# A change to a kernel

A Trainium2 kernel in raw Bass. Each change is traced through the code before it is run; then its result is given, and at the end why.

## The inputs

From the reference program:

~~~python
kernel_name = 'mk_hybrid_d1_jaxref_r4_8c7cec'
~~~

The reference program's inputs, by name, type and shape:

~~~text
L0_attn_a_x: float32 [4, 1024, 256]
L0_attn_a_Wd_q_w: float32 [256, 128]
L0_attn_a_Wd_q_b: float32 [128]
L0_attn_a_Wu_q_w: float32 [128, 256]
L0_attn_a_Wu_q_b: float32 [256]
L0_attn_a_Wq_r_w: float32 [128, 256]
L0_attn_a_Wq_r_b: float32 [256]
L0_attn_a_Wk_r_w: float32 [256, 256]
L0_attn_a_Wk_r_b: float32 [256]
L0_attn_a_Wd_kv_w: float32 [256, 128]
L0_attn_a_Wd_kv_b: float32 [128]
L0_attn_a_Wu_k_w: float32 [128, 256]
L0_attn_a_Wu_k_b: float32 [256]
L0_attn_a_Wu_v_w: float32 [128, 256]
L0_attn_a_Wu_v_b: float32 [256]
L0_attn_a_Wo_w: float32 [256, 256]
L0_attn_a_Wo_b: float32 [256]
L0_attn_b_W_x: float32 [256, 256]
L0_attn_b_W_z: float32 [256, 256]
L0_attn_b_W_params: float32 [96, 256]
L0_attn_b_conv_w: float32 [256, 1, 4]
L0_attn_b_W_dt: float32 [256, 64]
L0_attn_b_b_dt: float32 [256]
L0_attn_b_A_log: float32 [256, 16]
L0_attn_b_D_param: float32 [256]
L0_attn_b_W_out: float32 [256, 256]
L0_ffn_W_fc: float32 [1024, 256]
L0_ffn_W_proj: float32 [256, 1024]
~~~

## The kernel

This version passes the check below. Parts that the changes do not touch are left out, as marked.

~~~python
import numpy as np
from contextlib import ExitStack
import concourse.bass as bass
from concourse import mybir
F32 = mybir.dt.float32
BF16 = mybir.dt.bfloat16
I32 = mybir.dt.int32
ALU = mybir.AluOpType
ACT = mybir.ActivationFunctionType
AX_X = mybir.AxisListType.X
P = 128
B, S, D = 4, 1024, 256
T = B * S
TW = 512
NT = T // TW
TPB = S // TW
DC = D // P
# ... lines 18 to 20 left out
G = 4
NG = H // G
QT = S // P
FF = 4 * D
FC = FF // P
R = 64
NS = 16
TAPS = 4
EPS = 1e-5
SOFTMAX_SCALE = 1.0 / float(np.sqrt(np.float32(H + LAT + LAT)))
Q_PARTS = (0, 0, 1, 1, 0, 2)
K_PARTS = (0, 1, 0, 1, 2, 0)
SROWS = len(Q_PARTS) * HD
MROWS = SROWS + 3
# ... lines 35 to 61 left out
        self.nc, self.ctx = nc, ctx
    def sb(self, name, shape, dt=F32):
        return self.ctx.enter_context(self.nc.sbuf_tensor(name, shape, dt))
    def bank(self, name):
        return self.ctx.enter_context(self.nc.psum_tensor(name, [P, TW], F32))
    def sem(self, name):
        return self.ctx.enter_context(self.nc.semaphore(name))
def project(nc, io, xT, vT, split_scr, q_stack, k_stack):
    CHUNKS = 2 * DC
    with ExitStack() as ctx:
# ... lines 72 to 89 left out
        xn = m.sb("xn", [P, 2, DC, TW])
# ... lines 91 to 102 left out
        mean_ready, centred, squared = m.sem("mean_ready"), m.sem("centred"), m.sem("squared")
        var_ready, rs_guess, rs_step, normed = m.sem("var_ready"), m.sem("rs_guess"), m.sem("rs_step"), m.sem("normed")
        proj_ready, latent_kept, rotated = m.sem("proj_ready"), m.sem("latent_kept"), m.sem("rotated")
        summed, high_kept, mid_kept = m.sem("summed"), m.sem("high_kept"), m.sem("mid_kept")
# ... lines 107 to 119 left out
        UNITS = 16
# ... lines 121 to 167 left out
        def _(pe):
# ... lines 169 to 171 left out
            def turn(b, half):
                t = b * 2 + half
                pe.wait_ge(x_in[half], b * 16 + 16)
                for c in range(DC):
                    pe.wait_ge(x_kept, t * DC + c + 1)
                    for j in range(TW // P):
                        mm = nc.tensor.transpose(tr_bank[c][:, j * P:(j + 1) * P],
                                                 xin[:, half, j, c * P:(c + 1) * P], ident[:])
                    mm.then_inc(transposed, 1)
            def mean(b, half):
# ... lines 182 to 184 left out
                for c in range(DC):
                    mm = nc.tensor.matmul(mean_bank[:], mean_w[:], xT[:, c, bass.ds(t * TW, TW)],
                                          start=(c == 0), stop=(c == DC - 1))
                mm.then_inc(mean_ready, 1)
            def var(b, half):
                t = b * 2 + half
                pe.wait_ge(squared, t * DC + DC)
                pe.wait_ge(rs_step, t * 3 + 1)
                for c in range(DC):
                    mm = nc.tensor.matmul(var_bank[:], mean_w[:], sq[:, c], start=(c == 0), stop=(c == DC - 1))
                mm.then_inc(var_ready, 1)
            def project_unit(t, half, u):
# ... lines 197 to 207 left out
                bank = proj[u % 4]
                if u < 2:
                    products = [(bank[:], (wdq, wdkv)[u][:, k], xn[:, half, k]) for k in range(DC)]
                elif u >= 14:
                    for j in range(2):
                        tok = slice((2 * (u - 14) + j) * P, (2 * (u - 14) + j + 1) * P)
                        mm = nc.tensor.matmul(bank[:, j * D:(j + 1) * D], ct[:, 1, tok], wv[:], start=True, stop=True)
# ... lines 215 to 224 left out
                for k, (to, w, x) in enumerate(products):
                    mm = nc.tensor.matmul(to, w, x, start=(k == 0), stop=(k == len(products) - 1))
# ... lines 227 to 298 left out
        def _(dve):
# ... lines 300 to 325 left out
            def rotate(t, half, u):
                side, c = 1 - u % 2, u // 2
                n = t * 12 + 3 * u + 2
                bias = bcol[:, 2 + 6 * side + 3 * c:5 + 6 * side + 3 * c]
# ... lines 330 to 389 left out
def attend(nc, io, vT, split_scr, q_stack, k_stack, o_scr):
    NGT = B * NG
    UNITS = G * QT * 2
# ... lines 393 to 396 left out
    with ExitStack() as ctx:
# ... lines 398 to 410 left out
        score_bank = [m.ctx.enter_context(nc.psum_tensor(f"score_bank{i}", [P, 2, TW], F32)) for i in range(2)]
# ... lines 412 to 465 left out
        def _(pool):
# ... lines 467 to 477 left out
            def split(g, h):
# ... lines 479 to 502 left out
        def _(pe):
# ... lines 504 to 514 left out
            def scores(g, r, s, pair):
                pe.wait_ge(probs_ready, g * 2 * STEPS + 2 * s + pair + 1)
                qh, kt = s // QT, s % QT
                for j in (2 * pair, 2 * pair + 1):
                    mm = nc.tensor.matmul(score_bank[pair][:, j % 2], ks[r][0:MROWS, j, kt * P:(kt + 1) * P],
# ... lines 520 to 547 left out
            def pv(g, r, s):
# ... lines 549 to 554 left out
                for j in range(G):
                    mm = nc.tensor.matmul(o_bank[32 * j:32 * j + 32, :], vg[r][:, kt, j], probs[:, s % 2, j],
# ... lines 557 to 559 left out
            for n in range(HU):
# ... lines 561 to 563 left out
                for kh in range(2):
                    mm = nc.tensor.matmul(score_bank[n % 2][:, kh], qs[0][0:SROWS, half, j, qt * P:(qt + 1) * P],
# ... lines 566 to 575 left out
        def _(act):
            act.sem_inc(probs_ready, 2)
            def body(g, r, it, with_next):
                for s in range(STEPS):
                    act.wait_ge(pv_done, g * STEPS + (3 * STEPS + s - 1))
                    for pair in range(2):
                        act.wait_ge(scores_ready, g * 2 * STEPS + 2 * s + pair + 2)
                        nc.scalar.activation(probs[:, s % 2, 2 * pair:2 * pair + 2], score_bank[pair][:], ACT.Exp,
                                             scale=SOFTMAX_SCALE).then_inc(probs_ready, 1)
# ... lines 585 to 636 left out
class Norm:
# ... lines 638 to 643 left out
        self.set, self.mean_ready, self.centred, self.squared, self.var_ready, self.guessed, self.stepped, self.normed = (
            m.sem(n + tag) for n in ("norm_set", "mean_ready", "centred", "squared", "var_ready", "guessed",
                                     "stepped", "normed"))
# ... lines 647 to 665 left out
    def mean(self, nc, pe, t, at=None):
        pe.wait_ge(self.centred, t * DC + DC)
        for c in range(DC):
            mm = nc.tensor.matmul(self.mean_bank[:], self.mean_w[:], self.tile(c, t, at), start=(c == 0), stop=(c == DC - 1))
        mm.then_inc(self.mean_ready, 1)
    def centre(self, nc, dve, t, at=None):
# ... lines 672 to 681 left out
    def var(self, nc, pe, t):
        pe.wait_ge(self.squared, t * DC + DC)
        pe.wait_ge(self.stepped, t * 3 + 1)
        for c in range(DC):
            mm = nc.tensor.matmul(self.var_bank[:], self.mean_w[:], self.sq[:, c], start=(c == 0), stop=(c == DC - 1))
        mm.then_inc(self.var_ready, 1)
# ... lines 688 to 706 left out
def merge_heads(nc, io, xT, o_scr, recip_scr, xn, more_loads):
    with ExitStack() as ctx:
# ... lines 709 to 723 left out
        recips_ready, spread, divided, out_ready, x_new = (m.sem(n) for n in ("recips_ready", "spread", "divided", "out_ready", "mh_x_new"))
# ... lines 725 to 751 left out
        def _(pe):
            pe.wait_ge(consts_in, 48)
            pe.wait_ge(by_head_in, 16)
            def tile(b, half):
# ... lines 756 to 763 left out
                for c in range(DC):
                    pe.wait_ge(x_new, t * DC + c + 1)
                    for k in range(DC):
                        mm = nc.tensor.matmul(out_bank[c][:], wo[:, k, c * P:(c + 1) * P], o_n[:, half, k],
# ... lines 768 to 811 left out
def feed_weights(m, io, tag):
    wfc, wpr, xn = m.sb("wfc" + tag, [P, DC, FF]), m.sb("wpr" + tag, [P, FC, D]), m.sb("xn" + tag, [P, DC, T])
    return wfc, wpr, xn, [(wfc[:], io["W_fcT"].rearrange("(c p) f -> p c f", p=P)),
                          (wpr[:], io["W_projT"].rearrange("(f p) d -> p f d", p=P))]
def feed_forward(nc, io, xT, tag, given=None, out=None, xn_scan=None, more_loads=()):
    BANKS = 4
    MEAN, VAR, TURN = 2, 5, (5, 7)
    with ExitStack() as ctx:
        m = Mem(nc, ctx)
        wfc, wpr, xn, loads = given or feed_weights(m, io, tag)
# ... lines 822 to 832 left out
        y_bank = [m.bank(f"y_bank{c}" + tag) for c in range(DC)]
        turn_bank = norm.mean_bank
        more_in = m.sem("more_in" + tag)
        weights_in, hid_ready, relu_ready, hid_kept, y_ready, fired, x_new = (
            m.sem(n + tag) for n in ("weights_in", "hid_ready", "relu_ready", "hid_kept", "y_ready", "fired", "x_new"))
# ... lines 838 to 851 left out
        def _(sp):
# ... lines 853 to 859 left out
            if out is not None:
# ... lines 861 to 865 left out
                sp.wait_ge(sent, 16 * NT + 16)
# ... lines 867 to 870 left out
        def _(pe):
# ... lines 872 to 878 left out
            def project(t, f):
                pe.wait_ge(hid_kept, t * FC + f + 1 + BANKS)
                for c in range(DC):
                    if f == 0:
                        pe.wait_ge(x_new, t * DC + c + 1)
                    mm = nc.tensor.matmul(y_bank[c][:], wpr[:, f, c * P:(c + 1) * P], hid[:, f],
                                          start=(f == 0), stop=(f == FC - 1))
                    if f == FC - 1:
                        mm.then_inc(y_ready, 1)
            def turn(t, pair):
                pe.wait_ge(x_new, t * DC + 2 * DC)
                pe.wait_ge(x_kept, t * 2 + pair + 1)
                for j in range(2):
                    for c in range(DC):
                        mm = nc.tensor.transpose(turn_bank[:, (j * DC + c) * P:(j * DC + c + 1) * P],
                                                 made[:, c, (2 * pair + j) * P:(2 * pair + j + 1) * P], ident[:])
                mm.then_inc(turned, 1)
            def tile(t, with_last, with_next):
                pe.wait_ge(norm.normed, t * DC + 2 * DC)
                for f in range(FC):
                    pe.wait_ge(hid_kept, t * FC + f + 1)
                    for c in range(DC):
                        mm = nc.tensor.matmul(hid_bank[f % BANKS][:], wfc[:, c, f * P:(f + 1) * P],
                                              xn[:, c, bass.ds(t * TW, TW)], start=(c == 0), stop=(c == DC - 1))
                    mm.then_inc(hid_ready, 1)
# ... lines 904 to 911 left out
                    if f in TURN and with_last:
                        if with_next:
                            pe.wait_ge(norm.centred, t * DC + 3 * DC)
# ... lines 915 to 926 left out
        def _(act):
# ... lines 928 to 933 left out
            def keep_turned(t, pair):
                act.wait_ge(sent, t * 16 + 16)
                act.wait_ge(turned, t * 2 + pair + 1)
                nc.scalar.activation(x_out[:, 2 * pair:2 * pair + 2], turn_bank[:].rearrange("p (j d) -> p j d", j=2),
                                     ACT.Copy).then_inc(x_kept, 1)
            def tile(t, with_last, with_next):
                for f in range(FC):
                    act.wait_ge(hid_ready, t * FC + f + 1)
                    act.wait_ge(hid_kept, t * FC + f + BANKS - 1)
                    nc.scalar.activation(relu[:, f % 2], hid_bank[f % BANKS][:], ACT.Relu).then_inc(relu_ready, 1)
# ... lines 944 to 957 left out
        def _(dve):
            norm.start_dve(nc, dve)
            dve.sem_inc(hid_kept, BANKS)
            dve.sem_inc(x_new, DC)
# ... lines 962 to 964 left out
            def tile(t, with_last, with_next):
                for f in range(FC):
                    dve.wait_ge(relu_ready, t * FC + f + 1)
                    nc.vector.scalar_tensor_tensor(hid[:, f], hid_bank[f % BANKS][:], 0.0, relu[:, f % 2],
                                                   ALU.max, ALU.mult).then_inc(hid_kept, 1)
# ... lines 970 to 974 left out
                if for_scan:
                    norm.centre(nc, dve, NT + 1, 1)
                n = t * DC * LIF_STEPS
                for k in range(LIF_STEPS):
                    for c in range(DC):
                        if k == 0:
                            dve.wait_ge(y_ready, t * DC + c + 1)
                            nc.vector.tensor_scalar(count[:, c], y_bank[c][:], THETA[0], None, ALU.is_gt)\
                                .then_inc(fired, 1)
                        else:
                            dve.wait_ge(fired, n + DC * (k - 1) + c + 1)
                            nc.vector.scalar_tensor_tensor(count[:, c], y_bank[c][:], THETA[k], count[:, c],
                                                           ALU.is_gt, ALU.add).then_inc(fired, 1)
                if with_last:
                    dve.wait_ge(turned, t * 2)
                for c in range(DC):
                    dve.wait_ge(fired, n + DC * (LIF_STEPS - 1) + c + 1)
                    x = xT[:, c, bass.ds(t * TW, TW)]
                    nc.vector.scalar_tensor_tensor(x if out is None else made[:, c], count[:, c], 1.0 / LIF_STEPS, x,
                                                   ALU.mult, ALU.add).then_inc(x_new, 1)
                if for_scan:
                    norm.finish(nc, dve, NT + 1, lambda c, t: scan_tokens(c, 1))
            def scan_tokens(c, h):
                return xn_scan[:, c, TAPS - 1 + h * TW:TAPS - 1 + (h + 1) * TW]
            tiles(dve, tile)
def scan_weights(m, io):
    w = {n: m.sb(n + "_s", shape) for n, shape in (
        ("wx", [P, DC, D]), ("wz", [P, DC, D]), ("wout", [P, DC, D]), ("wpar", [P, DC, R + 2 * NS]), ("wdt", [R, D]),
        ("wtap", [P, TAPS, DC, D]), ("b_dt", [P, DC]), ("d_par", [P, DC]), ("ident", [P, P]), ("decay", [P, 6, DC, NS]))}
    loads = [(to, io[n].rearrange("(c p) n -> p c n", p=P)) for to, n in
             ((w["wx"][:], "W_xT"), (w["wz"][:], "W_zT"), (w["wout"][:], "W_outT"), (w["wpar"][:], "W_paramsT"),
              (w["decay"][:, 0], "A_log"))]
    loads += [(w["wdt"][:], io["W_dtT"]), (w["b_dt"][:], io["b_dt"]), (w["d_par"][:], io["D_param"]),
              (w["ident"][:], io["ident"])]
    loads += [(w["wtap"][:, :, c, :], io["conv"].partition_broadcast(P)) for c in range(DC)]
# ... lines 1010 to 1017 stand in the diff
            "wx", "wz", "wout", "wtap", "wpar", "wdt", "b_dt", "d_par", "ident"))
        decay = w["decay"]
        neg_a, a_col, is_small, not_small, a_den, a_rec = (decay[:, i] for i in range(6))
        d_diag = m.sb("d_diag", [P, DC, P])
        rec_diag = m.sb("rec_diag", [P, DC * NS, P])
        ones, minus_ones = m.sb("ones_s", [P, 1]), m.sb("minus_ones_s", [P, 1])
        mean_w, eps_col = m.sb("mean_w_s", [P, P]), m.sb("eps_col_s", [P, 1])
        small_any = m.sb("small_any", [P, 1])
        small_int = m.sb("small_int", [1, 1], I32)
        state = m.sb("state", [P, DC, NS])
        par = m.sb("par", [R + 2 * NS, TW])
        e_part, relu_part, log_part, one_part = (m.sb(n, [P, DC, TW]) for n in (
            "e_part", "relu_part", "log_part", "one_part"))
        dt, u, sz = (m.sb(n, [P, 2, DC, TW]) for n in ("dt", "u", "sz"))
# ... lines 1032 to 1056 stand in the diff
        def x_of(t, c):
            return xT[:, c, t * TW:(t + 1) * TW]
# ... lines 1059 to 1064 stand in the diff
                sp.wait_ge(par_kept, t + 1)
                sp.dma_start(bc_scr[t], par[R:R + 2 * NS]).then_inc(bc_out_done, 16)
            bc_out(0)
            for t in range(NT):
                sp.wait_ge(bc_out_done, 16 * (t + 1))
                for n in range(NS):
                    g = t * NS + n
# ... lines 1072 to 1078 stand in the diff
        def _(pool):
            nc.gpsimd.memset(mean_w[:], 1.0 / D).then_inc(consts_set, 1)
            nc.gpsimd.memset(eps_col[:], EPS).then_inc(consts_set, 1)
            nc.gpsimd.memset(xn[:, :, 0:TAPS - 1], 0.0).then_inc(consts_set, 1)
            nc.gpsimd.memset(ones[:], 1.0).then_inc(consts_set, 1)
            nc.gpsimd.memset(minus_ones[:], -1.0).then_inc(consts_set, 1)
            pool.wait_ge(decay_set, 6)
            nc.gpsimd.tensor_tensor(rec_diag[:], ident[:].unsqueeze(1).to_broadcast([P, DC * NS, P]),
                                    a_rec.rearrange("p f n -> p (f n)").unsqueeze(2).to_broadcast([P, DC * NS, P]),
                                    ALU.mult).then_inc(diag_set, 1)
            def make_input(g):
                t = g // NS
                pool.wait_ge(bc_in[g % BC], 16 * (g // BC) + 16)
# ... lines 1092 to 1112 stand in the diff
                for k, (to, x) in enumerate(pairs):
                    mm = nc.tensor.matmul(bank, to, x, start=(k == 0), stop=(k == len(pairs) - 1))
                mm.then_inc(done, 1)
            def mean(t):
                pe.wait_ge(soft_made, DC * t)
# ... lines 1118 to 1175 stand in the diff
                            nc.tensor.matmul(y_bank[k][:], d_diag[:, k], u[:, t % 2, k], start=False, stop=False)
# ... lines 1177 to 1226 stand in the diff
        def _(act):
            def square(t):
                k = t - TPB
                for c in range(DC):
                    act.wait_ge(centred, DC * k + c + 1)
                    if k:
                        act.wait_ge(var_ready, k)
                    nc.scalar.activation(sq[:, c], xc[:, c], ACT.Square).then_inc(squared, 1)
            def guess(t):
                k = t - TPB
                act.wait_ge(var_ready, k + 1)
                if k:
                    act.wait_ge(stepped, 3 * k)
                nc.scalar.activation(log_var[:], w1[:], ACT.Ln, bias=eps_col[:]).then_inc(guessed, 1)
                act.wait_ge(guessed, 2 * k + 1)
                nc.scalar.activation(guess_rs[:], log_var[:], ACT.Exp, scale=-0.5).then_inc(guessed, 1)
            def keep_par(t):
                act.wait_ge(par_made, t + 1)
                if t:
# ... lines 1246 to 1283 stand in the diff
                    if n == 0:
# ... lines 1285 to 1346 stand in the diff
            keep_state(UNITS - 1)
        @block.vector
        def _(dve):
            def centre(t):
                k = t - TPB
                dve.wait_ge(mean_ready, k + 1)
                if k:
                    dve.wait_ge(squared, DC * k)
                for c in range(DC):
                    nc.vector.tensor_tensor(xc[:, c], x_of(t, c), w0[:], ALU.subtract).then_inc(centred, 1)
            def finish(t):
                k = t - TPB
                dve.wait_ge(guessed, 2 * k + 2)
                nc.vector.scalar_tensor_tensor(w1[:], w1[:], EPS, guess_rs[:], ALU.add, ALU.mult).then_inc(stepped, 1)
                dve.wait_ge(stepped, 3 * k + 1)
                nc.vector.scalar_tensor_tensor(w1[:], w1[:], -0.5, guess_rs[:], ALU.mult, ALU.mult).then_inc(stepped, 1)
                dve.wait_ge(stepped, 3 * k + 2)
                nc.vector.scalar_tensor_tensor(w1[:], w1[:], 1.5, guess_rs[:], ALU.add, ALU.mult).then_inc(stepped, 1)
                dve.wait_ge(stepped, 3 * k + 3)
                dve.wait_ge(u_made, DC * t)
# ... lines 1367 to 1382 stand in the diff
                if t:
                    dve.wait_ge(out_made, DC * t)
                for f in range(DC):
                    nc.vector.tensor_tensor(gy[:, f], y_bank[f][:], sz[:, t % 2, f], ALU.mult).then_inc(gated, 1)
            def add(t, c, bank):
                dve.wait_ge(out_made, DC * t + c + 1)
# ... lines 1389 to 1395 stand in the diff
                    if DC * g + f:
                        dve.wait_ge(scaled, DC * g + f)
                    nc.vector.scalar_tensor_tensor(small_part[:], dt[:, t % 2, f], is_small[:, f, n:n + 1], x,
                                                   ALU.mult, ALU.mult)
                    dve.drain()
                    nc.vector.scalar_tensor_tensor(x, a, 1.0, x, ALU.subtract, ALU.mult)
                    dve.drain()
                    nc.vector.tensor_tensor(x, x, small_part[:], ALU.add).then_inc(scaled, 1)
                else:
# ... lines 1405 to 1416 stand in the diff
                nc.vector.tensor_scalar(d_diag[:, c], ident[:], d_par[:, c:c + 1], None, ALU.mult).then_inc(taps_set, 1)
            dve.wait_ge(exp_a, 1)
            nc.vector.tensor_scalar(a_col, a_den, -1.0, None, ALU.mult).then_inc(decay_set, 1)
            dve.wait_ge(decay_set, 1)
            nc.vector.tensor_scalar(is_small, a_den, 1e-8, None, ALU.is_lt).then_inc(decay_set, 1)
            dve.wait_ge(decay_set, 2)
            nc.vector.tensor_scalar(not_small, is_small, -1.0, 1.0, ALU.mult, ALU.add).then_inc(decay_set, 1)
            dve.wait_ge(decay_set, 3)
            nc.vector.scalar_tensor_tensor(a_den, a_col, 1e-10, not_small, ALU.add, ALU.mult).then_inc(decay_set, 1)
            dve.wait_ge(decay_set, 4)
            nc.vector.tensor_tensor(a_den, a_den, is_small, ALU.add).then_inc(decay_set, 1)
            dve.wait_ge(decay_set, 5)
            nc.vector.reciprocal(a_rec, a_den).then_inc(decay_set, 1)
            nc.vector.tensor_copy(neg_a, is_small).then_inc(decay_set, 1)
# ... lines 1431 to 1439 stand in the diff
                scale(0, 0, with_small)
                for t in range(NT):
                    more, norm_more = t + 1 < NT, t + 2 < NT
# ... lines 1443 to 1466 stand in the diff
                tiles(False)
            gate(NT - 1)
            add(NT - 1, 0, w0)
            add(NT - 1, 1, w1)
def lay_out(v):
    a = {k: np.asarray(x) for k, x in v.items()}
    def pairs_swapped(w):
        return w.reshape(*w.shape[:-1], D // 2, 2)[..., ::-1].reshape(w.shape)
    def cols(w):
        return w.reshape(DC, P).T
    at, mb = (lambda n: a["L0_attn_a_" + n]), (lambda n: a["L0_attn_b_" + n])
    q = [cols(x) for x in (at("Wq_r_b"), pairs_swapped(at("Wq_r_b")), at("Wu_q_b"))]
    k = [cols(x) for x in (at("Wk_r_b"), pairs_swapped(at("Wk_r_b")), at("Wu_k_b"))]
    bcol = np.stack([at("Wd_q_b"), at("Wd_kv_b")] + [x[:, c] for side in (q, k) for c in range(DC) for x in side], 1)
    theta = np.float32(10000.0) ** (np.float32(-2.0) * np.arange(D // 2, dtype=np.float32)) / np.float32(D // 2)
    angle = np.arange(S, dtype=np.float32)[:, None] * theta.astype(np.float32)[None, :]
    cos, sin = np.cos(angle), np.sin(angle)
    out = {
        "x": at("x"), "ident": np.eye(P, dtype=np.float32),
        "cos": np.repeat(cos.T, 2, axis=0), "sin": np.stack([-sin.T, sin.T], 1).reshape(D, S),
        "Wd_q": at("Wd_q_w"), "Wd_kv": at("Wd_kv_w"), "Wu_q": at("Wu_q_w"), "Wq_r": at("Wq_r_w"),
        "Wq_r_swap": pairs_swapped(at("Wq_r_w")), "Wu_k": at("Wu_k_w"), "Wk_r": at("Wk_r_w"),
        "Wk_r_swap": pairs_swapped(at("Wk_r_w")), "Wu_v": at("Wu_v_w"),
        "bv": np.broadcast_to(at("Wu_v_b"), (P, D)), "bcol_attn": bcol,
        "Wo": at("Wo_w"), "bo": cols(at("Wo_b")),
# ... lines 1492 to 1494 left out
        "W_outT": mb("W_out").T, "conv": mb("conv_w").reshape(D, TAPS).T, "b_dt": cols(mb("b_dt")),
# ... lines 1496 to 1498 left out
def program(nc, io, out):
# ... lines 1500 to 1502 left out
    bc_scr = nc.dram_tensor("bc_scr", (NT, 2 * NS, TW), F32, kind="Internal").ap()
    with ExitStack() as ctx:
        xT = ctx.enter_context(nc.sbuf_tensor("xT", [P, DC, T], F32))
        with ExitStack() as first:
            vT = first.enter_context(nc.sbuf_tensor("vT", [P, B * NG, QT, G * HD], F32))
# ... lines 1508 to 1521 left out
def kernel(**inputs):
# ... lines 1523 to 1526 left out
    io = {name[3:-5]: nc.dram_tensor(name, a.shape, mybir.dt.from_np(a.dtype), kind="ExternalInput").ap()
# ... lines 1528 to 1531 left out
~~~

## The check

Each version is built for the chip and then run in the instruction-level simulator with its race detector on. The run must end, and the outputs must be finite and agree with the reference within bounds. A version can fail by a data race, a semaphore race, a deadlock, NaN or inf, wrong values, a read of memory that it has not written, or a refusal by the build. The simulator fills memory that was never written with NaN and refuses most reads of bytes that still belong to an earlier tile. The race detector takes semaphore waits and drains, with what follows from them, as order. Queue order serves between TensorE's matmuls and transposes, except in the row-tile case below; on another engine it does not order a compute instruction's write after an earlier compute instruction's read, whatever the distance. It also counts as data races, when nothing orders them, two engines on one PSUM bank and 32-partition quadrant, reads included; two matmuls from different row tiles of one tiling mode into one bank and quadrant; and two Pool instructions in which different Q7 cores both read or both write the same 16 partitions, the cores being counted from each operand's start partition. A wait on an engine's compute instruction covers its earlier compute instructions. Most reads of SBUF or PSUM bytes last written under another tensor's name are refused, padding included.

## Change 1, to the kernel above

~~~diff
--- before.py
+++ after.py
@@ -1010,8 +1010,12 @@
     return w, loads
 def scan(nc, io, xT, xn, w, bc_scr):
     RING = 6
+    OUTS = 5
+    AHEAD = 3
+    LAG = 3
     BC = 6
     D_UNIT = 8
+    ON_DVE = (3, 5)
     with ExitStack() as ctx:
         m = Mem(nc, ctx)
         wx, wz, wout, wtap, wpar, wdt, b_dt, d_par, ident = (w[n] for n in (
@@ -1032,25 +1036,27 @@
         gy = m.sb("gy", [P, DC, TW])
         bc = m.sb("bc", [P, BC, 2, TW])
         ring = m.sb("ring", [P, RING, DC, TW])
+        outs = m.sb("outs", [P, OUTS, DC, TW])
         small_part = m.sb("small_part", [P, TW])
         xc, sq = m.sb("xc_s", [P, DC, TW]), m.sb("sq_s", [P, DC, TW])
         log_var, guess_rs = m.sb("log_var", [P, TW]), m.sb("guess_rs", [P, TW])
-        a_bank = [[m.bank(f"a_bank{i}{f}") for f in range(DC)] for i in range(2)]
+        a_bank = [m.ctx.enter_context(nc.psum_tensor(f"a_bank{i}", [P, DC, TW], F32)) for i in range(2)]
         y_bank = [m.bank(f"ys_bank{f}") for f in range(DC)]
         w0, w1 = m.bank("work0"), m.bank("work1")
         (exp_a, decay_set, small_summed, consts_set, taps_set, diag_set, bc_out_done) = (m.sem(n + "_s") for n in (
             "exp_a", "decay_set", "small_summed", "consts_set", "taps_set", "diag_set", "bc_out_done"))
         (mean_ready, centred, squared, var_ready, guessed, stepped, normed) = (m.sem(n + "_s") for n in (
             "mean_ready", "centred", "squared", "var_ready", "guessed", "stepped", "normed"))
-        (par_made, par_kept, u_made, u_kept, dt_made, split, soft_made, soft_step, z_made, z_kept) = (
+        (par_made, par_kept, u_made, u_kept, dt_made, split, soft_made, soft_step, z_made, z_kept, one_made, less_one) = (
             m.sem(n + "_s") for n in ("par_made", "par_kept", "u_made", "u_kept", "dt_made", "split", "soft_made",
-                                      "soft_step", "z_made", "z_kept"))
-        (decays, inputs, scaled, scanned, state_kept, weighted, summed, gated, out_made, x_new) = (
-            m.sem(n + "_s") for n in ("decays", "inputs", "scaled", "scanned", "state_kept", "weighted", "summed",
-                                      "gated", "out_made", "x_new"))
+                                      "soft_step", "z_made", "z_kept", "one_made", "less_one"))
+        (decays, inputs, scaled, scanned, state_kept, weighted, dve_weighted, summed, gated, out_made, x_new) = (
+            m.sem(n + "_s") for n in ("decays", "inputs", "scaled", "scanned", "state_kept", "weighted", "dve_weighted",
+                                      "summed", "gated", "out_made", "x_new"))
         bc_in = [m.sem(f"bc_in{i}") for i in range(BC)]
         block = ctx.enter_context(nc.Block())
         UNITS = NT * NS
+        SPLIT = 8
         def at(t, start=0):
             first = TAPS - 1 + t % TPB * TW - start
             return slice(first, first + TW)
@@ -1059,6 +1065,11 @@
         def states_before(g):
             t, n = g // NS, g % NS
             return (t + 1) // TPB * NS + (n if t % TPB == 0 else 0)
+        def on_dve(g):
+            return g % NS in ON_DVE
+        def weighted_by(g):
+            mine = on_dve(g)
+            return (dve_weighted if mine else weighted), sum(on_dve(k) == mine for k in range(g + 1))
         @block.sync
         def _(sp):
             def bc_out(t):
@@ -1072,7 +1083,7 @@
                     if n == 12 and t + 1 < NT:
                         bc_out(t + 1)
                     if g >= BC:
-                        sp.wait_ge(weighted, g - BC + 1)
+                        sp.wait_ge(*weighted_by(g - BC))
                     sp.dma_start(bc[:, g % BC], bc_scr[t].rearrange("(g n) t -> n g t", n=NS)[n].partition_broadcast(P))\
                         .then_inc(bc_in[g % BC], 16)
         @block.gpsimd
@@ -1092,21 +1103,24 @@
                 if g % NS == 0:
                     pool.wait_ge(u_kept, DC * t + DC)
                 if g >= RING:
-                    pool.wait_ge(summed, g - RING + 1)
+                    pool.wait_ge(*weighted_by(g - RING))
+                    if (g - RING) // NS % TPB == 0:
+                        pool.wait_ge(state_kept, states_before(g - RING) + 1)
                 nc.gpsimd.tensor_tensor(ring[:, g % RING], u[:, t % 2], bc[:, g % BC, 0:1].to_broadcast([P, DC, TW]),
                                         ALU.mult).then_inc(inputs, 1)
             def weigh(g):
                 pool.wait_ge(scanned, DC * g + DC)
-                if g // NS % TPB == 0:
-                    pool.wait_ge(state_kept, states_before(g) + 1)
-                nc.gpsimd.tensor_tensor(ring[:, g % RING], ring[:, g % RING],
+                if g >= OUTS:
+                    pool.wait_ge(summed, g - OUTS + 1)
+                nc.gpsimd.tensor_tensor(outs[:, g % OUTS], ring[:, g % RING],
                                         bc[:, g % BC, 1:2].to_broadcast([P, DC, TW]), ALU.mult).then_inc(weighted, 1)
-            make_input(0)
-            make_input(1)
+            for g in range(AHEAD):
+                make_input(g)
             for g in range(UNITS):
-                if g + 2 < UNITS:
-                    make_input(g + 2)
-                weigh(g)
+                if g + AHEAD < UNITS:
+                    make_input(g + AHEAD)
+                if not on_dve(g):
+                    weigh(g)
         @block.tensor
         def _(pe):
             def product(bank, pairs, done):
@@ -1118,58 +1132,36 @@
                 product(w0[:], [(mean_w[:], x_of(t, c)) for c in range(DC)], mean_ready)
             def var(t):
                 pe.wait_ge(squared, DC * (t - TPB) + DC)
-                if t > TPB:
-                    pe.wait_ge(x_new, DC * (t - 2))
-                else:
-                    pe.wait_ge(z_kept, DC * t)
+                pe.wait_ge(z_kept, DC * t)
                 product(w1[:], [(mean_w[:], sq[:, c]) for c in range(DC)], var_ready)
             def parameters(t):
                 if t >= TPB:
                     pe.wait_ge(normed, DC * (t - TPB) + DC)
+                    pe.wait_ge(x_new, DC * (t - TPB))
                 elif t > 0:
                     pe.wait_ge(soft_made, DC * t)
                 product(w0[0:R + 2 * NS], [(wpar[:, c], xn[:, c, at(t)]) for c in range(DC)], par_made)
-            def u_taps(t, f, taps):
-                if taps[0] == 0:
-                    if f == 1:
-                        pe.wait_ge(u_kept, DC * t + 1)
-                    elif 0 < t < TPB:
-                        pe.wait_ge(z_kept, DC * t)
+            def u_taps(t, f, taps, bank):
                 for tap in taps:
                     for c in range(DC):
-                        mm = nc.tensor.matmul(w1[:], wtap[:, tap, c, f * P:(f + 1) * P], xn[:, c, at(t, TAPS - 1 - tap)],
+                        mm = nc.tensor.matmul(bank, wtap[:, tap, c, f * P:(f + 1) * P], xn[:, c, at(t, TAPS - 1 - tap)],
                                               start=(tap == 0 and c == 0), stop=(tap == TAPS - 1 and c == DC - 1))
                 if taps[-1] == TAPS - 1:
                     mm.then_inc(u_made, 1)
-            def step_size(t, f):
-                if f == 0:
-                    pe.wait_ge(par_kept, t + 1)
-                else:
-                    pe.wait_ge(soft_made, DC * t + 1)
-                product(w0[:], [(wdt[:, f * P:(f + 1) * P], par[0:R])], dt_made)
-            def z_half(t, f):
-                if f == 0:
-                    pe.wait_ge(u_kept, DC * t + DC)
-                else:
-                    pe.wait_ge(z_kept, DC * t + 1)
-                product(w1[:], [(wz[:, c, f * P:(f + 1) * P], xn[:, c, at(t)]) for c in range(DC)], z_made)
+            def step_size(t, f, bank):
+                product(bank, [(wdt[:, f * P:(f + 1) * P], par[0:R])], dt_made)
+            def z_half(t, f, bank):
+                product(bank, [(wz[:, c, f * P:(f + 1) * P], xn[:, c, at(t)]) for c in range(DC)], z_made)
             def out(t, c, bank):
                 pe.wait_ge(gated, DC * t + DC)
-                if c == 1:
-                    if bank is w1:
-                        pe.wait_ge(x_new, DC * t + 1)
-                elif t + 2 < NT:
-                    pe.wait_ge(z_kept, DC * (t + 2) + DC)
-                else:
-                    pe.wait_ge(x_new, DC * t)
                 product(bank[:], [(wout[:, f, c * P:(c + 1) * P], gy[:, f]) for f in range(DC)], out_made)
             def unit_sum(g):
                 t, n = g // NS, g % NS
                 if n == 0:
                     pe.wait_ge(gated, DC * t)
-                pe.wait_ge(weighted, g + 1)
+                pe.wait_ge(*weighted_by(g))
                 for f in range(DC):
-                    mm = nc.tensor.matmul(y_bank[f][:], rec_diag[:, f * NS + n], ring[:, g % RING, f],
+                    mm = nc.tensor.matmul(y_bank[f][:], rec_diag[:, f * NS + n], outs[:, g % OUTS, f],
                                           start=(n == 0), stop=(n == NS - 1))
                     if n == D_UNIT and f == 0:
                         for k in range(DC):
@@ -1177,50 +1169,71 @@
                 mm.then_inc(summed, 1)
             pe.wait_ge(consts_set, 5)
             parameters(0)
+            pe.wait_ge(par_kept, 1)
+            step_size(0, 0, a_bank[0][:, 0])
+            step_size(0, 1, a_bank[0][:, 1])
             pe.wait_ge(taps_set, TAPS + DC)
-            u_taps(0, 0, range(TAPS))
-            step_size(0, 0)
-            u_taps(0, 1, range(TAPS))
-            step_size(0, 1)
+            u_taps(0, 0, range(TAPS), y_bank[0][:])
+            u_taps(0, 1, range(TAPS), y_bank[1][:])
             pe.wait_ge(decay_set, 8)
-            nc.tensor.matmul(y_bank[0][0:1, 0:1], small_any[:], ones[:], start=True, stop=True).then_inc(small_summed, 1)
-            z_half(0, 0)
-            z_half(0, 1)
+            nc.tensor.matmul(w1[0:1, 0:1], small_any[:], ones[:], start=True, stop=True).then_inc(small_summed, 1)
+            z_half(0, 0, a_bank[1][:, 0])
+            z_half(0, 1, a_bank[1][:, 1])
             pe.wait_ge(diag_set, 1)
             pe.wait_ge(decay_set, 9)
+            pe.wait_ge(u_kept, DC)
             for t in range(NT):
                 more, norm_more = t + 1 < NT, t + 2 < NT
                 for n in range(NS):
-                    if t * NS + n >= 2:
-                        unit_sum(t * NS + n - 2)
+                    if t * NS + n >= LAG:
+                        unit_sum(t * NS + n - LAG)
+                    if n == 0:
+                        if t >= TPB:
+                            pe.wait_ge(x_new, DC * (t - 2) + 1)
+                            out(t - 2, 1, w0)
+                        if more and t + 1 >= TPB:
+                            var(t + 1)
                     if more:
-                        if n == 1:
+                        if n == 2:
                             parameters(t + 1)
-                            u_taps(t + 1, 0, (0, 1))
-                        if n == 2:
-                            u_taps(t + 1, 0, (2, 3))
+                            if t + 1 < TPB:
+                                pe.wait_ge(z_kept, DC * (t + 1))
+                            u_taps(t + 1, 0, (0, 1), w1[:])
                         if n == 3:
-                            step_size(t + 1, 0)
+                            u_taps(t + 1, 0, (2, 3), w1[:])
                         if n == 4:
-                            u_taps(t + 1, 1, (0, 1))
+                            pe.wait_ge(par_kept, t + 2)
+                            step_size(t + 1, 0, w0[:])
                         if n == 5:
-                            u_taps(t + 1, 1, (2, 3))
-                        if n == 8:
-                            step_size(t + 1, 1)
-                        if n == 9:
-                            z_half(t + 1, 0)
-                        if n == 11:
-                            z_half(t + 1, 1)
-                    if t and n == 12:
-                        out(t - 1, 0, w1)
-                    if norm_more and n == 13:
+                            pe.wait_ge(u_kept, DC * (t + 1) + 1)
+                            u_taps(t + 1, 1, (0, 1), w1[:])
+                        if n == 6:
+                            pe.wait_ge(split, SPLIT * (t + 1) + 2)
+                            step_size(t + 1, 1, w0[:])
+                            u_taps(t + 1, 1, (2, 3), w1[:])
+                        if n == 10:
+                            pe.wait_ge(u_kept, DC * (t + 1) + DC)
+                            z_half(t + 1, 0, w1[:])
+                        if n == 13:
+                            pe.wait_ge(z_kept, DC * (t + 1) + 1)
+                            z_half(t + 1, 1, w1[:])
+                    if norm_more and n == 12:
                         mean(t + 2)
-                    if t and n == 14:
+                    if t and more and n == 14:
+                        if norm_more:
+                            pe.wait_ge(centred, DC * t + DC)
+                        else:
+                            pe.wait_ge(soft_made, DC * (t + 2))
+                        out(t - 1, 0, w0)
+                    if not more and n == 5:
+                        pe.wait_ge(x_new, DC * (t - 1))
+                        out(t - 1, 0, w0)
+                    if not more and n == 6:
+                        pe.wait_ge(z_kept, DC * (t + 1))
                         out(t - 1, 1, w1)
-                    if norm_more and n == 15:
-                        var(t + 2)
-            unit_sum(UNITS - 2)
-            unit_sum(UNITS - 1)
+            for g in range(UNITS - LAG, UNITS):
+                unit_sum(g)
+            pe.wait_ge(x_new, DC * (NT - 1))
             out(NT - 1, 0, w0)
             out(NT - 1, 1, w1)
         @block.scalar
@@ -1246,38 +1259,38 @@
                     act.wait_ge(bc_out_done, 16 * t)
                     act.wait_ge(dt_made, DC * t)
                 nc.scalar.activation(par[:], w0[0:R + 2 * NS], ACT.Copy).then_inc(par_kept, 1)
-            def silu_u(t, f):
+            def silu_u(t, f, bank):
                 act.wait_ge(u_made, DC * t + f + 1)
                 if t >= 2:
                     act.wait_ge(summed, (t - 1) * NS)
-                nc.scalar.activation(u[:, t % 2, f], w1[:], ACT.Silu).then_inc(u_kept, 1)
-                nc.scalar.preload_act_table_set("natural_log_exp_and_others")
-            def silu_z(t, f):
+                nc.scalar.activation(u[:, t % 2, f], bank, ACT.Silu).then_inc(u_kept, 1)
+            def silu_z(t, f, bank):
                 act.wait_ge(z_made, DC * t + f + 1)
                 if t >= 2:
                     act.wait_ge(gated, DC * (t - 1))
-                nc.scalar.activation(sz[:, t % 2, f], w1[:], ACT.Silu).then_inc(z_kept, 1)
+                nc.scalar.activation(sz[:, t % 2, f], bank, ACT.Silu).then_inc(z_kept, 1)
+            def exp_tables():
                 nc.scalar.preload_act_table_set("natural_log_exp_and_others")
-            def soft_exp(t, f):
+            def soft_split(t, f, bank):
                 act.wait_ge(dt_made, DC * t + f + 1)
                 if t:
-                    act.wait_ge(soft_made, DC * (t - 1) + f + 1)
-                i = (DC * t + f) * 6
-                nc.scalar.activation(e_part[:, f], w0[:], ACT.Abs, bias=b_dt[:, f:f + 1]).then_inc(split, 1)
-                nc.scalar.activation(relu_part[:, f], w0[:], ACT.Relu, bias=b_dt[:, f:f + 1]).then_inc(split, 1)
-                act.wait_ge(split, i + 1)
+                    act.wait_ge(soft_made, DC * t)
+                nc.scalar.activation(e_part[:, f], bank, ACT.Abs, bias=b_dt[:, f:f + 1]).then_inc(split, 1)
+                nc.scalar.activation(relu_part[:, f], bank, ACT.Relu, bias=b_dt[:, f:f + 1]).then_inc(split, 1)
+            def soft_exp(t, f):
+                act.wait_ge(split, SPLIT * t + 2 * f + 1)
                 nc.scalar.activation(e_part[:, f], e_part[:, f], ACT.Exp, scale=-1.0).then_inc(split, 1)
-            def soft_log(t, f):
-                i = (DC * t + f) * 6
-                act.wait_ge(split, i + 3)
+            def soft_log(t):
                 nc.scalar.preload_act_table_set("natural_log")
-                nc.scalar.activation(log_part[:, f], e_part[:, f], ACT.Ln, bias=ones[:]).then_inc(split, 1)
-                nc.scalar.preload_act_table_set("natural_log_exp_and_others")
-            def soft_rest(t, f):
-                i = (DC * t + f) * 6
-                nc.scalar.activation(one_part[:, f], e_part[:, f], ACT.Identity, bias=ones[:]).then_inc(split, 1)
-                act.wait_ge(split, i + 5)
-                nc.scalar.activation(w0[:], one_part[:, f], ACT.Identity, bias=minus_ones[:]).then_inc(split, 1)
+                for f in range(DC):
+                    act.wait_ge(split, SPLIT * t + 5 + f)
+                    nc.scalar.activation(log_part[:, f], e_part[:, f], ACT.Ln, bias=ones[:]).then_inc(split, 1)
+            def soft_one(t, f):
+                nc.scalar.activation(one_part[:, f], e_part[:, f], ACT.Identity, bias=ones[:]).then_inc(one_made, 1)
+            def soft_less_one(t, f, bank):
+                act.wait_ge(one_made, DC * t + f + 1)
+                act.wait_ge(split, SPLIT * t + 4)
+                nc.scalar.activation(bank, one_part[:, f], ACT.Identity, bias=minus_ones[:]).then_inc(less_one, 1)
             def make_decay(g):
                 t, n = g // NS, g % NS
                 for f in range(DC):
@@ -1285,62 +1298,83 @@
                         act.wait_ge(soft_made, DC * t + f + 1)
                     if g >= 2:
                         act.wait_ge(scanned, DC * (g - 2) + f + 1)
-                    nc.scalar.activation(a_bank[g % 2][f][:], dt[:, t % 2, f], ACT.Exp, scale=a_col[:, f, n:n + 1])\
+                        if on_dve(g - 2):
+                            act.wait_ge(*weighted_by(g - 2))
+                            if (g - 2) // NS % TPB == 0:
+                                act.wait_ge(state_kept, states_before(g - 2) + 1)
+                    nc.scalar.activation(a_bank[g % 2][:, f], dt[:, t % 2, f], ACT.Exp, scale=a_col[:, f, n:n + 1])\
                         .then_inc(decays, 1)
             def keep_state(g):
                 t, n = g // NS, g % NS
                 if t % TPB == 0:
                     act.wait_ge(scanned, DC * g + DC)
+                    if on_dve(g):
+                        act.wait_ge(*weighted_by(g))
                     if t >= TPB:
                         act.wait_ge(scanned, DC * (g - NS) + DC)
-                    nc.scalar.activation(state[:, :, n], ring[:, g % RING, :, TW - 1], ACT.Copy).then_inc(state_kept, 1)
+                    h = a_bank[g % 2] if on_dve(g) else ring[:, g % RING]
+                    nc.scalar.activation(state[:, :, n], h[:, :, TW - 1], ACT.Copy).then_inc(state_kept, 1)
             nc.scalar.activation(a_den, neg_a, ACT.Exp).then_inc(exp_a, 1)
             nc.scalar.preload_act_table_set("natural_log_exp_and_others")
             act.wait_ge(consts_set, 5)
             keep_par(0)
-            silu_u(0, 0)
-            soft_exp(0, 0)
-            soft_log(0, 0)
-            soft_rest(0, 0)
-            silu_u(0, 1)
-            soft_exp(0, 1)
-            soft_log(0, 1)
-            soft_rest(0, 1)
+            for f in range(DC):
+                soft_split(0, f, a_bank[0][:, f])
+            for f in range(DC):
+                soft_exp(0, f)
+            soft_log(0)
+            for f in range(DC):
+                soft_one(0, f)
+                soft_less_one(0, f, a_bank[0][:, f])
+            for f in range(DC):
+                silu_u(0, f, y_bank[f][:])
+            for f in range(DC):
+                silu_z(0, f, a_bank[1][:, f])
+            exp_tables()
+            act.wait_ge(z_kept, DC)
             act.wait_ge(decay_set, 1)
             for t in range(NT):
                 more, norm_more = t + 1 < NT, t + 2 < NT
                 for n in range(NS):
                     g = t * NS + n
+                    if g >= 2 and on_dve(g - 2):
+                        keep_state(g - 2)
                     make_decay(g)
-                    if g >= 2:
+                    if g >= 2 and not on_dve(g - 2):
                         keep_state(g - 2)
-                    if t == 0 and n < DC:
-                        silu_z(0, n)
                     if t and more and n == 0:
                         guess(t + 1)
                     if more:
-                        if n == 2:
+                        if n == 3:
                             keep_par(t + 1)
                         if n == 4:
-                            silu_u(t + 1, 0)
+                            silu_u(t + 1, 0, w1[:])
+                            exp_tables()
                         if n == 5:
+                            soft_split(t + 1, 0, w0[:])
+                        if n == 6:
+                            soft_split(t + 1, 1, w0[:])
                             soft_exp(t + 1, 0)
-                        if n == 6:
-                            soft_log(t + 1, 0)
+                            soft_exp(t + 1, 1)
                         if n == 7:
-                            soft_rest(t + 1, 0)
+                            soft_log(t + 1)
+                            exp_tables()
                         if n == 8:
-                            silu_u(t + 1, 1)
+                            soft_one(t + 1, 0)
+                            soft_less_one(t + 1, 0, w0[:])
+                            soft_one(t + 1, 1)
                         if n == 9:
-                            silu_z(t + 1, 0)
+                            silu_u(t + 1, 1, w1[:])
+                            exp_tables()
                         if n == 10:
-                            soft_exp(t + 1, 1)
-                        if n == 11:
-                            soft_log(t + 1, 1)
+                            act.wait_ge(soft_made, DC * (t + 1) + 1)
+                            soft_less_one(t + 1, 1, w0[:])
                         if n == 12:
-                            soft_rest(t + 1, 1)
-                        if n == 13:
-                            silu_z(t + 1, 1)
+                            silu_z(t + 1, 0, w1[:])
+                            exp_tables()
+                        if n == 14:
+                            silu_z(t + 1, 1, w1[:])
+                            exp_tables()
                     if norm_more and n == 15:
                         square(t + 2)
             keep_state(UNITS - 2)
@@ -1367,16 +1401,17 @@
                 dve.wait_ge(z_made, DC * t)
                 for c in range(DC):
                     nc.vector.tensor_tensor(xn[:, c, at(t)], xc[:, c], w1[:], ALU.mult).then_inc(normed, 1)
-            def soft(t, f):
+            def soft(t, f, bank):
                 i = DC * t + f
-                dve.wait_ge(split, 6 * i + 6)
-                nc.vector.tensor_tensor(w0[:], e_part[:, f], w0[:], ALU.subtract).then_inc(soft_step, 1)
+                dve.wait_ge(less_one, i + 1)
+                nc.vector.tensor_tensor(bank, e_part[:, f], bank, ALU.subtract).then_inc(soft_step, 1)
+                dve.wait_ge(split, SPLIT * t + 7 + f)
                 dve.wait_ge(soft_step, 2 * i + 1)
-                nc.vector.tensor_tensor(w0[:], w0[:], log_part[:, f], ALU.add).then_inc(soft_step, 1)
+                nc.vector.tensor_tensor(bank, bank, log_part[:, f], ALU.add).then_inc(soft_step, 1)
                 dve.wait_ge(soft_step, 2 * i + 2)
                 if t >= 2:
                     dve.wait_ge(decays, DC * NS * (t - 1))
-                nc.vector.tensor_tensor(dt[:, t % 2, f], w0[:], relu_part[:, f], ALU.add).then_inc(soft_made, 1)
+                nc.vector.tensor_tensor(dt[:, t % 2, f], bank, relu_part[:, f], ALU.add).then_inc(soft_made, 1)
             def gate(t):
                 dve.wait_ge(summed, NS * t + NS)
                 dve.wait_ge(z_kept, DC * t + DC)
@@ -1389,7 +1424,7 @@
                 nc.vector.tensor_tensor(x_of(t, c), bank[:], x_of(t, c), ALU.add).then_inc(x_new, 1)
             def scale(g, f, with_small):
                 t, n = g // NS, g % NS
-                x, a = ring[:, g % RING, f], a_bank[g % 2][f][:]
+                x, a = ring[:, g % RING, f], a_bank[g % 2][:, f]
                 dve.wait_ge(decays, DC * g + f + 1)
                 dve.wait_ge(inputs, g + 1)
                 if with_small:
@@ -1405,12 +1440,18 @@
                     nc.vector.scalar_tensor_tensor(x, a, 1.0, x, ALU.subtract, ALU.mult).then_inc(scaled, 1)
             def run(g, f):
                 t, n = g // NS, g % NS
-                x, a = ring[:, g % RING, f], a_bank[g % 2][f][:]
+                x, a = ring[:, g % RING, f], a_bank[g % 2][:, f]
                 dve.wait_ge(scaled, DC * g + f + 1)
                 if t % TPB:
                     dve.wait_ge(state_kept, states_before(g - NS) + 1)
-                nc.vector.tensor_tensor_scan(x, a, x, state[:, f, n:n + 1] if t % TPB else 0.0, ALU.mult, ALU.add)\
+                nc.vector.tensor_tensor_scan(a if on_dve(g) else x, a, x, state[:, f, n:n + 1] if t % TPB else 0.0, ALU.mult, ALU.add)\
                     .then_inc(scanned, 1)
+            def weigh(g):
+                dve.wait_ge(scanned, DC * g + DC)
+                if g >= OUTS:
+                    dve.wait_ge(summed, g - OUTS + 1)
+                nc.vector.tensor_tensor(outs[:, g % OUTS], a_bank[g % 2][:], bc[:, g % BC, 1:2].to_broadcast([P, DC, TW]),
+                                        ALU.mult).then_inc(dve_weighted, 1)
             for tap in range(TAPS):
                 nc.vector.tensor_tensor(wtap[:, tap], wtap[:, tap], wx[:], ALU.mult).then_inc(taps_set, 1)
             for c in range(DC):
@@ -1431,9 +1472,9 @@
             dve.wait_ge(decay_set, 7)
             nc.vector.tensor_reduce(small_any[:], neg_a.rearrange("p c n -> p (c n)"), AX_X, ALU.add).then_inc(decay_set, 1)
             for f in range(DC):
-                soft(0, f)
+                soft(0, f, a_bank[0][:, f])
             dve.wait_ge(small_summed, 1)
-            nc.vector.tensor_copy(small_int[:], y_bank[0][0:1, 0:1]).then_inc(decay_set, 1)
+            nc.vector.tensor_copy(small_int[:], w1[0:1, 0:1]).then_inc(decay_set, 1)
             dve.wait_ge(decay_set, 9)
             small = dve.value_load(small_int[:])
             def tiles(with_small):
@@ -1443,24 +1484,30 @@
                     for n in range(NS):
                         g = t * NS + n
                         scale(g, 1, with_small)
+                        if g and on_dve(g - 1):
+                            weigh(g - 1)
                         run(g, 0)
                         if g + 1 < UNITS:
                             scale(g + 1, 0, with_small)
                         run(g, 1)
                         if t and n == 1:
                             gate(t - 1)
-                        if more and n == 6:
-                            soft(t + 1, 0)
-                        if more and n == 11:
-                            soft(t + 1, 1)
-                        if t and n == 12:
-                            add(t - 1, 0, w1)
-                        if norm_more and n == 13:
+                        if more and n == 7:
+                            soft(t + 1, 0, w0[:])
+                        if more and n == 9:
+                            soft(t + 1, 1, w0[:])
+                        if norm_more and n == 11:
                             centre(t + 2)
-                        if t and n == 14:
-                            add(t - 1, 1, w1)
+                        if t and more and n == 13:
+                            add(t - 1, 0, w0)
+                        if t and more and n == 15:
+                            add(t - 1, 1, w0)
                         if norm_more and n == 15:
                             finish(t + 2)
+                        if not more and n == 5:
+                            add(t - 1, 0, w0)
+                        if not more and n == 6:
+                            add(t - 1, 1, w1)
             with dve.If(small != 0):
                 tiles(True)
             with dve.Else():
~~~

### Trace

1. Hunks in order.
   - Constants OUTS=5, AHEAD=3, LAG=3, ON_DVE=(3,5).
   - New `outs` [P,5,2,512]. `a_bank` becomes two tensors of two banks each. New semaphores `one_made`, `less_one`, `dve_weighted`; SPLIT=8. Helpers `on_dve`, `weighted_by`.
   - SP: `bc` reuse waits on `weighted_by`.
   - Pool: three inputs ahead, `weigh` writes `outs`, units 3 and 5 skipped.
   - PE: waits moved to call sites; the use of `w0`/`w1` is reordered; sums lag by 3.
   - ACT: softplus split up, both halves sharing one table load; `keep_state` may read `a_bank`.
   - DVE: `soft` takes a bank, the scan writes `a_bank` for units 3 and 5, new `weigh`, `add` mostly on `w0`.
   Here NT=8, TPB=2, DC=2, NS=16, UNITS=128.

2. Space. PSUM: 2x2 `a_bank`, 2 `y_bank`, `w0`, `w1` make exactly 8 banks. SBUF per partition: xT 32768, xn about 8216 (3+1024 columns by `at`), weights with ident and decay 17424, d_diag and rec_diag 17408, mean_w, state and small columns 660, par 2048, four parts 16384, dt/u/sz 24576, gy 4096, bc 24576, ring 24576, outs 20480, small_part 2048, xc/sq 8192, log_var/guess_rs 4096. The sum is 207548 bytes. The Trainium skill gives about 208 KiB usable, so it fits by about 5 KiB, on the inferred xn width.

3. Legality of new operands. The scan for units 3 and 5 takes `a` from PSUM, `x` from SBUF, and writes fp32 over `a`. `weigh` on DVE has one PSUM input and one SBUF input. The Trainium skill allows one PSUM tensor input per VectorE instruction, so both are legal. Pool's `weigh` touches only `ring`, `bc` and `outs`, all SBUF.

4. `weighted_by` counts. For g=3: `dve_weighted` >= 1; g=5: 2; g=4: `weighted` >= 4 (units 0,1,2,4); g=19: `dve_weighted` >= 3. Each semaphore has one incrementing engine, in program order, so no foreign increment can satisfy a wait.

5. `outs` slots. Can unit 5 on DVE overwrite slot 0 while PE reads unit 0? `dve.wait_ge(summed, g - OUTS + 1)` is summed >= 1, unit 0 done. Pool has the same wait. The two writers are ordered through PE, which waited on the earlier weight. PE reads after `weighted_by(g)`.

6. `ring` and `bc`. make_input(9) reuses slot 3, last read by the DVE scan of unit 3; `dve_weighted` >= 1 covers that earlier DVE instruction. make_input(6) waits weighted >= 1 and state_kept >= 1, so ACT's read of unit 0's final column is done. DVE's read of `bc` has its load ordered by bc_in, then `inputs`, then `scaled`. The SP overwrite waits for the weighing, which itself follows make_input.

7. `a_bank` hazards at unit 3. Scans fill a_bank[1]; DVE weighs unit 3 at step 4, before run(4,0). ACT at step 5 runs keep_state(3), waiting on scanned and dve_weighted >= 1, so ACT and DVE do not read the bank together. make_decay(5) then waits dve_weighted >= 1 and state_kept >= 4 before overwriting. In an odd tile keep_state does nothing and that wait is rightly skipped. Is there a cycle? weigh(3) follows scale(4,1), which needs make_decay(4), issued earlier. scale(5,0), which needs make_decay(5), comes after weigh(3). The order is consistent.

8. Softplus counts for tile t: Abs0 8t+1, Relu0 +2, Abs1 +3, Relu1 +4, Exp +5,+6, Ln +7,+8. `soft_exp` waits 8t+1 and 8t+3; `soft_log` 8t+5+f; `soft_less_one` 8t+4; DVE 8t+7+f. All match. ACT same-engine reuse of `one_part`, `e_part` and `log_part` in the next tile: `soft_split` waits soft_made >= 2t, and DVE had waited on `less_one` and `split` before those, so the earlier reads are complete.

9. `w0` through a middle tile t=2.
   - n=0: x_new >= 1, out(0,1).
   - n=2: parameters(3) waits normed >= 4 and x_new >= 2.
   - n=4: par_kept >= 4, step_size(3,0).
   - n=6: split >= 26, which is Relu0 of tile 3, then step_size(3,1).
   - ACT n=8 writes w0 after split >= 28; DVE soft reads it; ACT n=10 waits soft_made >= 7.
   - n=12: mean(4) waits soft_made >= 8.
   - n=14: centred >= 6, out(1,0).
   Every change of owner has a wait. In tile 0, parameters(1) waits soft_made >= 2, and PE already waited par_kept >= 1.

10. `w1` in the same tile: var(3) at n=0 waits z_kept >= 6; taps at n=2 follow normed, which comes after the finish's reads. The second half waits u_kept >= 7, z_half u_kept >= 8, its second half z_kept >= 7. In tile 0 the small matmul's `w1[0:1,0:1]` is read before decay_set 9, which PE waits for; taps(1) add z_kept >= 2.

11. Prologue. `a_bank[0]` serves the step sizes: make_decay(0) waits soft_made f+1, after DVE's last read of that bank. `a_bank[1]` serves z: ACT waits z_kept >= 2. `y_bank` serves taps: PE waits u_kept >= 2 before unit 0.

12. Deadlock candidates.
   - DVE n=7 waits ACT n=8: make_decay(8) needs only scanned(6).
   - DVE n=9 waits ACT n=10, which needs scanned(8) and soft_made from n=7.
   - DVE n=11 waits PE n=12: unit_sum(9), scanned at n=9.
   - DVE n=13 waits PE n=14: unit 11, centred from n=11, z_kept from ACT 12.
   - DVE n=15 waits PE's next n=0: unit 13; `out` precedes `var` there. Then finish waits ACT's next n=0, needing scanned(14).
   - gate(0) at DVE step 17 waits unit 15 at PE step 18; Pool's make_input(18), queued before weigh(15), needs only unit 12.
   - weigh(21) at step 22 needs unit 16 summed, which needs gate(0) from step 17.
   No wait closes a cycle.

13. Last tile, t=7. PE n=5 waits x_new >= 12, which is add(5,1) at t=6 n=15, then out(6,0,w0); n=6 waits z_kept >= 16, out(6,1,w1). Units 125 to 127 follow; x_new >= 14 frees both banks for out(7). Tiles 0 to 7 each get two adds.

14. `gy`: gate(t-1) waits out_made 2(t-1), and out(t-2,1) is issued at PE n=0, before unit 15 of tile t-1 is summed. It closes without a cycle. `xn` rewriting in finish(t+2) waits u_made and z_made >= 2(t+2), all reached by n=13.

15. Weighing: no fault was met. The riskiest new access is ACT's make_decay overwriting a bank that holds a scanned state; `act.wait_ge(*weighted_by(g - 2))` with the state_kept wait closes it. The forecast is a pass, with residual risk in the dense `w0` schedule and the tight SBUF total.

Verdict before the run: it passes the check (chance of passing: 84 in 100).

### Result

The version passed the check. It also gave the right result on a Trainium2 chip.

## Why change 1 passed

A near version failed with a data race:

~~~text
PsumBankConflict: PSUM bank conflict (core 0): Activation READ(a_bank1) and the earlier DVE READ(a_bank1) both use PSUM bank 2, partitions 0-31, and nothing orders them: the earlier instruction is DVE instruction #1669 and engine Activation is only synchronized with DVE instructions through #1667.
Prior Instruction I-12398 : DVE TensorTensor wait:S[scanned_s]>=8 out=[dt.float32@outs_set+3072:[[5120, 128], [1, 1024]]] in=[dt.float32@a_bank1_set:[[1024, 128], [1, 1024]], dt.float32@bc_set+3584:[[6144, 128], [0, 2], [1, 512]]] op=AluOpType.mult  update:S[dve_weighted_s]++1
[cut]
~~~

From that version to this one:

~~~diff
--- before.py
+++ after.py
@@ -1301,4 +1301,6 @@
                         if on_dve(g - 2):
                             act.wait_ge(*weighted_by(g - 2))
+                            if (g - 2) // NS % TPB == 0:
+                                act.wait_ge(state_kept, states_before(g - 2) + 1)
                     nc.scalar.activation(a_bank[g % 2][:, f], dt[:, t % 2, f], ACT.Exp, scale=a_col[:, f, n:n + 1])\
                         .then_inc(decays, 1)
@@ -1307,4 +1309,6 @@
                 if t % TPB == 0:
                     act.wait_ge(scanned, DC * g + DC)
+                    if on_dve(g):
+                        act.wait_ge(*weighted_by(g))
                     if t >= TPB:
                         act.wait_ge(scanned, DC * (g - NS) + DC)
@@ -1425,4 +1429,6 @@
                 dve.wait_ge(inputs, g + 1)
                 if with_small:
+                    if DC * g + f:
+                        dve.wait_ge(scaled, DC * g + f)
                     nc.vector.scalar_tensor_tensor(small_part[:], dt[:, t % 2, f], is_small[:, f, n:n + 1], x,
                                                    ALU.mult, ALU.mult)
~~~

The easiest place to break is the scanned state that units 3 and 5 of each tile leave in PSUM. In units whose tile satisfies `t % TPB == 0`, DVE's `weigh(g)` and ACT's `keep_state(g)` both read `a_bank[g % 2]`. ACT's `scanned` wait orders it after the scan only; `weigh(3)` is a later DVE instruction.

The near version lacked `if on_dve(g): act.wait_ge(*weighted_by(g))` in `keep_state`. Its message shows exactly that: the DVE read writes `outs_set+3072` (slot 3) from `bc_set+3584` (slot 3, second half) after `scanned_s>=8`, so it is unit 3. ACT was synchronized only through #1667, and the read is #1669. The ACT READ is likely `keep_state(3)`; its instruction text is not printed.

Rule, from the message and the check: two engines on one PSUM bank and quadrant need an order, reads included. The Trainium skill's PSUM page agrees and reports such read pairs as hardware errors; the near version on the chip: not run.

With the line, ACT waits `dve_weighted` >= 1 before reading. No cycle follows: `weigh(3)` needs `scale(4, 1)` and hence `make_decay(4)`, which ACT issues before `keep_state(3)`.

The trace in hindsight. The forecast was right. Step 7 decided it: it finds `keep_state(3)` waiting on `scanned` and `dve_weighted` >= 1, which is the order the near version lacked. Step 15 names the later overwrite by `make_decay` as the riskiest access; the near message names the read pair instead, which step 7 had closed. Step 2 rests on an inferred `xn` width, whose allocation is left out; its total of 207548 bytes recounts correctly, and the build settles that the kernel fits. The completed run settles the deadlock candidates of step 12 for this input. The chip run gave the right result.

To carry over. When a scan's result moves into a PSUM bank that two engines then read, check that the second reader waits for the first reader's instruction and not only for the write; a pair of reads on one bank and quadrant needs an order too.
